# A change to a kernel

A Trainium2 kernel in Tile for eight cores. Each change is traced through the code before it is run; then its result is given, and at the end why.

## The reference

~~~python
import numpy as np
import jax
import jax.numpy as jnp
def _softmax(x, axis=-1):
    return jax.nn.softmax(x, axis=axis)
def _gelu(x):
    return jax.nn.gelu(x, approximate=True)
def _silu(x):
    return jax.nn.silu(x)
def _sigmoid(x):
    return jax.nn.sigmoid(x)
def _layernorm(x, axis=-1, eps=1e-05):
    m = jnp.mean(x, axis=axis, keepdims=True)
    v = jnp.var(x, axis=axis, keepdims=True)
    return (x - m) / jnp.sqrt(v + eps)
def _scatter_add(tgt, idx, src, axis=0):
    return tgt.at[idx].add(src)
def _segment_sum(src, seg, n):
    return jax.ops.segment_sum(src, seg, n)
kernel_name = 'mk_cond_seq_d1_seqx_r2_440f1b'
def setup_float32(seed: int=0):
    np.random.seed(seed)
    _w = jnp.asarray
    def _rec_inputs():
        import jax
        import jax.numpy as jnp
        _rk = jax.random.key(0)
        x = 1.648e-05 + 1 * jax.random.normal(jax.random.fold_in(_rk, 1), (8, 512, 576), jnp.float32)
        _lenS = 512 - jax.random.randint(jax.random.fold_in(_rk, 7), (8,), 0, max(1, 512 // 4) + 1, jnp.int32)
        _lenS2 = 512 - jax.random.randint(jax.random.fold_in(_rk, 8), (8,), 0, max(1, 512 // 4) + 1, jnp.int32)
        cond_1152 = 0.00914911 + 1.00357 * jax.random.normal(jax.random.fold_in(_rk, 11), (8, 576), jnp.float32)
        return (x, cond_1152)
    x, cond_1152 = _rec_inputs()
    def _L0_cond_setup():
        import math
        import jax, jax.numpy as jnp
        import numpy as np
        B, T, D = (8, 512, 576)
        H = 16
        E = 4
        EPS = 1e-06
        def _layer_norm(x):
            mu = jnp.mean(x, axis=-1, keepdims=True)
            var = jnp.mean(jnp.square(x - mu), axis=-1, keepdims=True)
            return (x - mu) * jax.lax.rsqrt(var + EPS)
        def _modulate(x, shift, scale):
            return x * (1.0 + scale) + shift
        def _attention(y, qkv_w, qkv_b, out_w, out_b):
            b, t, d = y.shape
            hd = d // H
            qkv = y @ qkv_w + qkv_b
            q, k, v = jnp.split(qkv, 3, axis=-1)
            q = q.reshape(b, t, H, hd).transpose(0, 2, 1, 3)
            k = k.reshape(b, t, H, hd).transpose(0, 2, 1, 3)
            v = v.reshape(b, t, H, hd).transpose(0, 2, 1, 3)
            scores = jnp.einsum('bhqd,bhkd->bhqk', q, k) / math.sqrt(hd)
            attn = jax.nn.softmax(scores, axis=-1)
            out = jnp.einsum('bhqk,bhkd->bhqd', attn, v)
            out = out.transpose(0, 2, 1, 3).reshape(b, t, d)
            return out @ out_w + out_b
        key = jax.random.key(0)
        ks = jax.random.split(key, 12)
        std = 0.02
        return {'x': jax.random.normal(ks[0], (B, T, D), dtype=jnp.float32), 'c': jax.random.normal(ks[1], (B, D), dtype=jnp.float32), 'qkv_w': jax.random.normal(ks[2], (D, 3 * D), dtype=jnp.float32) * std, 'qkv_b': jnp.zeros((3 * D,), dtype=jnp.float32), 'out_w': jax.random.normal(ks[3], (D, D), dtype=jnp.float32) * std, 'out_b': jnp.zeros((D,), dtype=jnp.float32), 'w1': jax.random.normal(ks[4], (D, E * D), dtype=jnp.float32) * std, 'b1': jnp.zeros((E * D,), dtype=jnp.float32), 'w2': jax.random.normal(ks[5], (E * D, D), dtype=jnp.float32) * std, 'b2': jnp.zeros((D,), dtype=jnp.float32), 'ada_w': jax.random.normal(ks[6], (D, 6 * D), dtype=jnp.float32) * std, 'ada_b': jnp.zeros((6 * D,), dtype=jnp.float32)}
    _L0_cond_all = _L0_cond_setup()
    _L0_cond_in = {k: v for k, v in _L0_cond_all.items() if k in ('qkv_w', 'qkv_b', 'out_w', 'out_b', 'w1', 'b1', 'w2', 'b2', 'ada_w', 'ada_b')}
    del _L0_cond_all
    return {'x': x, 'cond_1152': cond_1152, 'L0_cond_qkv_w': _L0_cond_in['qkv_w'], 'L0_cond_qkv_b': _L0_cond_in['qkv_b'], 'L0_cond_out_w': _L0_cond_in['out_w'], 'L0_cond_out_b': _L0_cond_in['out_b'], 'L0_cond_w1': _L0_cond_in['w1'], 'L0_cond_b1': _L0_cond_in['b1'], 'L0_cond_w2': _L0_cond_in['w2'], 'L0_cond_b2': _L0_cond_in['b2'], 'L0_cond_ada_w': _L0_cond_in['ada_w'], 'L0_cond_ada_b': _L0_cond_in['ada_b']}
def reference_float32(x, cond_1152, L0_cond_qkv_w, L0_cond_qkv_b, L0_cond_out_w, L0_cond_out_b, L0_cond_w1, L0_cond_b1, L0_cond_w2, L0_cond_b2, L0_cond_ada_w, L0_cond_ada_b):
    import jax
    import jax.numpy as jnp
    def _L0_cond_ref(x, c, qkv_w, qkv_b, out_w, out_b, w1, b1, w2, b2, ada_w, ada_b):
        import math
        import jax, jax.numpy as jnp
        import numpy as np
        B, T, D = (8, 512, 576)
        H = 16
        E = 4
        EPS = 1e-06
        def _layer_norm(x):
            mu = jnp.mean(x, axis=-1, keepdims=True)
            var = jnp.mean(jnp.square(x - mu), axis=-1, keepdims=True)
            return (x - mu) * jax.lax.rsqrt(var + EPS)
        def _modulate(x, shift, scale):
            return x * (1.0 + scale) + shift
        def _attention(y, qkv_w, qkv_b, out_w, out_b):
            b, t, d = y.shape
            hd = d // H
            qkv = y @ qkv_w + qkv_b
            q, k, v = jnp.split(qkv, 3, axis=-1)
            q = q.reshape(b, t, H, hd).transpose(0, 2, 1, 3)
            k = k.reshape(b, t, H, hd).transpose(0, 2, 1, 3)
            v = v.reshape(b, t, H, hd).transpose(0, 2, 1, 3)
            scores = jnp.einsum('bhqd,bhkd->bhqk', q, k) / math.sqrt(hd)
            attn = jax.nn.softmax(scores, axis=-1)
            out = jnp.einsum('bhqk,bhkd->bhqd', attn, v)
            out = out.transpose(0, 2, 1, 3).reshape(b, t, d)
            return out @ out_w + out_b
        mods = (jax.nn.silu(c) @ ada_w + ada_b)[:, None, :]
        m0, m1, m2, m3, m4, m5 = jnp.split(mods, 6, axis=-1)
        y = _modulate(_layer_norm(x), m0, m1)
        x = x + m2 * _attention(y, qkv_w, qkv_b, out_w, out_b)
        y = _modulate(_layer_norm(x), m3, m4)
        y = jax.nn.gelu(y @ w1 + b1, approximate=True)
        x = x + m5 * (y @ w2 + b2)
        return x
    x = _L0_cond_ref(x, cond_1152, L0_cond_qkv_w, L0_cond_qkv_b, L0_cond_out_w, L0_cond_out_b, L0_cond_w1, L0_cond_b1, L0_cond_w2, L0_cond_b2, L0_cond_ada_w, L0_cond_ada_b)
    return x
_drawn_inputs = setup_float32
def setup_float32(seed=0):
    import zlib
    import numpy as np
    out = dict(_drawn_inputs(seed))
    spreads = {'L0_cond_qkv_b': (0.0, 0.574),
     'L0_cond_out_b': (0.0, 0.1),
     'L0_cond_b1': (0.0, 0.452),
     'L0_cond_b2': (0.0, 0.286),
     'L0_cond_ada_b': (0.0, 0.1)}
    factors = {}
    for name, (base, spread) in spreads.items():
        noise = np.random.default_rng([zlib.crc32(name.encode()), seed]).standard_normal(out[name].shape)
        drawn = base * np.exp(spread * noise) if base else spread * noise
        out[name] = jnp.asarray(drawn.astype(out[name].dtype))
    for name, factor in factors.items():
        out[name] = (out[name] * factor).astype(out[name].dtype)
    return out
def setup_inputs():
    return {k: jnp.asarray(v).astype(jnp.bfloat16) for k, v in setup_float32(0).items()}
def reference(**inputs):
    out = reference_float32(**{k: v.astype(jnp.float32) for k, v in inputs.items()})
    return jax.tree.map(lambda v: v.astype(jnp.bfloat16), out)
~~~

## The kernel

This version passes the check below.

~~~python
import contextlib
from concourse import bass, mybir
from concourse.masks import make_identity
from concourse.libnrt import PhysicalAddress
from concourse.replica_groups import get_dma_mask_from_physical, logical_to_physical_core_id
BF = mybir.dt.bfloat16
F32 = mybir.dt.float32
I32 = mybir.dt.int32
AX = mybir.AxisListType.X
ACT = mybir.ActivationFunctionType
ALU = mybir.AluOpType
B, T, D, H, HD, E = 8, 512, 576, 16, 36, 4
F = E * D
EPS = 1e-6
KC = [(112 * i, 112) for i in range(4)] + [(448, 128)]
NT = T // 128
NM = F // 128
LIMIT = 70.0 * 6.0
def input_shard_spec():
    ax = ("core_a", "core_b", "hbm")
    return {"x": (ax, None, None), "cond_1152": (ax, None)}
def kernel(tc, ins, outs):
    nc = tc.nc
    x, c = ins["x"], ins["cond_1152"]
    qkv_w, qkv_b = ins["L0_cond_qkv_w"], ins["L0_cond_qkv_b"]
    out_w, out_b = ins["L0_cond_out_w"], ins["L0_cond_out_b"]
    w1, b1 = ins["L0_cond_w1"], ins["L0_cond_b1"]
    w2, b2 = ins["L0_cond_w2"], ins["L0_cond_b2"]
    ada_w, ada_b = ins["L0_cond_ada_w"], ins["L0_cond_ada_b"]
    out = outs[0]
    def row_ap(src, offset, dims):
        a = src[:].copy()
        return bass.AP(tensor=a.tensor, offset=a.offset + offset, ap=[list(d) for d in dims])
    with (
        tc.sbuf_pool(name="w", bufs=1) as wp,
        tc.sbuf_pool(name="act", bufs=1) as ap_,
        tc.sbuf_pool(name="p", bufs=5) as pp,
        tc.sbuf_pool(name="tmp", bufs=2) as tp,
        contextlib.ExitStack() as banks,
    ):
        def psum(ns, np_):
            banks.close()
            return (
                banks.enter_context(tc.psum_pool(name="ps_s", bufs=ns)),
                banks.enter_context(tc.psum_pool(name="ps_p", bufs=np_)),
            )
        pss, psp = psum(2, 4)
        identf = wp.tile([128, 128], F32, name="identf")
        make_identity(nc, identf[:])
        nc.scalar.preload_act_table_set("natural_log_exp_and_others")
        vec1 = wp.tile([32, 128], BF, name="vec1")
        vec2 = wp.tile([64, 128], BF, name="vec2")
        nc.vector.memset(vec1[:], 0.0)
        nc.vector.memset(vec2[:], 0.0)
        xt = wp.tile([128, NT, D], BF, name="xt")
        ada01 = wp.tile([128, 5, 2 * D], BF, name="ada01", tag="ada01")
        ada25 = wp.tile([128, 5, 4 * D], BF, name="ada25", tag="big")
        wqkv = wp.tile([128, 5, 3 * D], BF, name="wqkv", tag="wqkv")
        wo = wp.tile([128, 5, D], BF, name="wo")
        w1s = wp.tile([128, 5, F], BF, name="w1s")
        w2s = wp.tile([128, NM, D], BF, name="w2s")
        b2r = wp.tile([128, D], BF, name="b2r")
        b25 = wp.tile([128, 2, D], BF, name="b25")
        def load_kc(dst, src, c0, c1, eng, d0=None):
            e0 = c0 if d0 is None else d0
            e1 = e0 + c1 - c0
            eng.dma_start(out=dst[:112, 0:4, e0:e1], in_=src[0:448, c0:c1].rearrange("(k p) c -> p k c", p=112))
            eng.dma_start(out=dst[:, 4, e0:e1], in_=src[448:576, c0:c1])
        xv = x[0].rearrange("(p t) d -> p t d", t=NT)
        nc.sync.dma_start(out=xt[:, 0:2, :], in_=xv[:, 0:2, :])
        nc.scalar.dma_start(out=vec1[10:15, :], in_=row_ap(c, 0, [(112, 5), (1, 128)]))
        nc.sync.dma_start(out=vec1[0:10, :], in_=row_ap(ada_b, 0, [(D, 2), (112, 5), (1, 128)]))
        load_kc(ada01, ada_w, 0, 2 * D, nc.sync)
        nc.sync.dma_start(out=xt[:, 2:4, :], in_=xv[:, 2:4, :])
        for n in range(2):
            nc.gpsimd.dma_start(
                out=vec2[33 + 4 * n : 37 + 4 * n, :].rearrange("j (g d) -> j g d", g=4),
                in_=row_ap(qkv_b, n * D, [(144, 4), (36, 4), (1, 32)]),
            )
        qb = wp.tile([33, 2 * D], BF, name="qb")
        nc.gpsimd.dma_start(out=qb[32:33, :], in_=row_ap(qkv_b, 0, [(2 * D, 1), (1, 2 * D)]))
        nc.gpsimd.dma_start(out=vec2[0:18, :], in_=row_ap(b1, 0, [(128, NM), (1, 128)]))
        nc.gpsimd.dma_start(out=vec2[18:23, :], in_=row_ap(qkv_b, 2 * D, [(112, 5), (1, 128)]))
        nc.gpsimd.dma_start(out=vec2[44:64, :], in_=row_ap(ada_b, 2 * D, [(D, 4), (112, 5), (1, 128)]))
        for c0, c1 in ((0, 288), (D, D + 288), (288, D), (D + 288, 2 * D), (2 * D, 3 * D)):
            load_kc(wqkv, qkv_w, c0, c1, nc.sync)
        load_kc(ada25, ada_w, 2 * D, 6 * D, nc.sync, 0)
        nc.sync.dma_start(out=b25[:], in_=row_ap(ada_b, 2 * D, [(0, 128), (3 * D, 2), (1, D)]))
        load_kc(wo, out_w, 0, D, nc.sync)
        nc.sync.dma_start(out=wo[112:113, 0, :], in_=row_ap(out_b, 0, [(D, 1), (1, D)]))
        nc.sync.dma_start(out=b2r[:], in_=row_ap(b2, 0, [(0, 128), (1, D)]))
        nc.sync.dma_start(out=w2s[:], in_=w2[:, :].rearrange("(k p) c -> p k c", p=128))
        load_kc(w1s, w1, 0, F, nc.sync)
        ident = wp.tile([128, 128], BF, name="ident")
        gm = wp.tile([128, 4], F32, name="gm")
        jm = wp.tile([128, 4], F32, name="jm")
        sm = wp.tile([128, 4], F32, name="sm")
        qm = wp.tile([128, 1], F32, name="qm")
        perm = wp.tile([128, 128], BF, name="perm")
        ones = wp.tile([128, 1], F32, name="ones")
        nhalf = wp.tile([128, 1], F32, name="nhalf")
        epsb = wp.tile([128, 1], F32, name="epsb")
        vT1 = wp.tile([128, 32], F32, name="vT1")
        vT2 = wp.tile([128, 64], F32, name="vT2")
        yT = ap_.tile([128, 5, T], BF, name="yT", tag="yT")
        qT = ap_.tile([128, 5, T], BF, name="qT", tag="qT")
        kT = ap_.tile([128, 8, T], BF, name="kT", tag="kT")
        V = ap_.tile([128, NT, H, HD + 1], BF, name="V", tag="V")
        qam = wp.tile([128, 5], F32, name="qam")
        kam = wp.tile([128, 5], F32, name="kam")
        wx = wp.tile([128, 5, 128], BF, name="wx")
        xb = ap_.tile([128, NT, D], F32, name="xb")
        scb = wp.tile([128, 5, 128], BF, name="scb")
        b2m = wp.tile([128, D], F32, name="b2m")
        attn = ap_.tile([128, NT, H, HD], BF, name="attn")
        atn = attn[:].rearrange("p t h d -> p t (h d)")
        x2 = ap_.tile([128, NT, D], F32, name="x2")
        aT = ap_.tile([128, 5, T], BF, name="aT")
        y2T = ap_.tile([128, 5, T], BF, name="y2T", tag="yT")
        ET = mybir.EngineType
        order = lambda: tc.manual_schedule(engines={ET.PE, ET.Activation, ET.DVE, ET.Pool})
        def mods_mm(name, pair, ka, kb, ps=None):
            if ps is None:
                ps = psp.tile([128, 10], F32, name=name + "_ps", tag="p")
            for kk in range(ka, kb):
                kn = KC[kk][1]
                for n, m in enumerate(pair):
                    for ci, (c0, _) in enumerate(KC):
                        src = ada01 if m < 2 else ada25
                        col = (m if m < 2 else m - 2) * D + c0
                        nc.tensor.matmul(
                            ps[:, n * 5 + ci : n * 5 + ci + 1],
                            src[:kn, kk, col : col + 128],
                            sc[:kn, kk : kk + 1],
                            start=kk == 0 and n == 0 and ci == 0,
                            stop=kk == 4,
                            skip_group_check=True,
                        )
            return ps
        def mods_add(name, ps, bias):
            r = wp.tile([128, 10], F32, name=name)
            nc.vector.tensor_add(r[:], ps[:], bias)
            nc.vector.tensor_scalar_add(r[:, 5:10], r[:, 5:10], 1.0)
            return r
        def mods_row(r, n, hf):
            ps = psp.tile([128, 288], F32, name="mrow_ps", tag="p")
            sl = slice(hf * 288, hf * 288 + 288)
            for kk, (k0, kn) in enumerate(KC):
                c0 = 3 * n * D + hf * 288
                nc.tensor.matmul(ps[:], scb[:kn, kk, :], ada25[:kn, kk, c0 : c0 + 288], start=kk == 0, stop=kk == 4)
            nc.vector.tensor_add(r[:, sl], ps[:], b25[:, n, sl])
        def ln_stats(src, name):
            st = tp.tile([128, 2, 6], F32, name=name + "_st")
            for hf in range(2):
                nc.vector.bn_stats(st[:, hf, :], src[:, hf * 288 : hf * 288 + 288])
            mv = tp.tile([128, 2], F32, name=name + "_mv")
            nc.vector.bn_aggr(mv[:], st[:])
            return mv
        def ln_norm(src, t, mv, rs, name):
            xn = ap_.tile([128, D], BF, name=f"{name}_xn{t}", tag=f"xn{t}")
            nc.vector.tensor_scalar(xn[:], src, mv[:, 0:1], rs[:], ALU.subtract, ALU.mult)
            return xn
        def affine(eng, dst, src, mul, add):
            if eng == 0:
                nc.vector.tensor_scalar(dst, src, mul, add, ALU.mult, ALU.add)
            else:
                nc.scalar.activation(dst, src, ACT.Identity, bias=add, scale=mul)
        with order():
            nc.gpsimd.memset(ones[:], 1.0)
            nc.gpsimd.memset(nhalf[:], -0.5)
            nc.gpsimd.memset(epsb[:], EPS)
            for n in range(2):
                nc.gpsimd.tensor_copy(
                    vec2[32:33, :].rearrange("p (g n j d) -> p n g j d", g=4, n=2, j=4)[:, n],
                    qb[32:33, n * D : n * D + D].rearrange("p (j g d) -> p g j d", j=4, g=4)[:, :, :, 32:36],
                )
            nc.vector.tensor_copy(ident[:], identf[:])
            nc.vector.reduce_sum(gm[:], identf[:].rearrange("p (g r) -> p g r", g=4), axis=AX)
            for j in range(4):
                nc.vector.reduce_sum(jm[:, j : j + 1], identf[:].rearrange("p (g r) -> p g r", g=4)[:, :, 4 * j : 4 * j + 4], axis=mybir.AxisListType.XY)
            nc.vector.reduce_sum(sm[:], identf[:].rearrange("p (g r) -> p r g", g=4)[:, 16:20, :], axis=AX)
            nc.vector.reduce_sum(qm[:], jm[:], axis=AX)
            mvs, rss, xns = [], [], []
            ypair = [[None, None], [None, None]]
            def ln1_a(t):
                mv = ln_stats(xt[:, t, :], f"ln1{t}")
                lv = tp.tile([128, 1], F32, name=f"lv{t}")
                nc.scalar.activation(lv[:], mv[:, 1:2], ACT.Ln, bias=epsb[:])
                rs = tp.tile([128, 1], F32, name=f"rs{t}")
                nc.scalar.activation(rs[:], lv[:], ACT.Exp, scale=-0.5)
                mvs.append(mv)
                rss.append(rs)
            def ln1_b(t):
                xn = ln_norm(xt[:, t, :], t, mvs[t], rss[t], "ln1")
                if t % 2 == 0:
                    ypair[t // 2] = [psp.tile([128, 4, 256], BF, name=f"yps{t}{j}", tag="p") for j in range(2)]
                for kk, (k0, kn) in enumerate(KC):
                    nc.tensor.transpose(ypair[t // 2][kk % 2][:kn, kk // 2, t % 2 * 128 : t % 2 * 128 + 128], xn[:, k0 : k0 + kn], ident[:])
            v_ps = psp.tile([128, 32], BF, name="v_ps", tag="p")
            nc.tensor.transpose(v_ps[:], vec1[:], ident[:32, :32])
            def y_evac(half):
                for kk, (k0, kn) in enumerate(KC):
                    affine(kk % 2, yT[:kn, kk, half * 256 : half * 256 + 256], ypair[half][kk % 2][:kn, kk // 2, :], m01[:kn, 5 + kk : 6 + kk], m01[:kn, kk : kk + 1])
            ln1_a(0)
            ln1_a(1)
            nc.vector.tensor_copy(vT1[:], v_ps[:])
            cT = vT1[:, 10:15]
            sig = wp.tile([128, 5], F32, name="sig")
            nc.scalar.activation(sig[:], cT, ACT.Exp, scale=-1.0)
            ln1_b(0)
            nc.vector.tensor_scalar_add(sig[:], sig[:], 1.0)
            nc.vector.reciprocal(sig[:], sig[:])
            sc = wp.tile([128, 5], BF, name="sc")
            nc.vector.tensor_mul(sc[:], sig[:], cT)
            ln1_b(1)
            m01 = mods_add("m01", mods_mm("m01", (0, 1), 0, 5), vT1[:, 0:10])
            y_evac(0)
            def heads_mm(ps, col, kk, cols):
                kn = KC[kk][1]
                for g in range(4):
                    c0 = col + HD * g
                    nc.tensor.matmul(ps[32 * g : 32 * g + 32, cols], wqkv[:kn, kk, c0 : c0 + 32], yT[:kn, kk, cols], start=kk == 0, stop=kk == 4)
            def qk_half(half, cols, pss_):
                for kk in range(5):
                    for col, ps in zip(cols, pss_):
                        heads_mm(ps, col, kk, slice(half * 256, half * 256 + 256))
            qps = pss.tile([128, 2, T], F32, name="qps", tag="s")
            kps = pss.tile([128, 2, T], F32, name="kps", tag="s")
            qps = [qps[:, j, :] for j in range(2)]
            kps = [kps[:, j, :] for j in range(2)]
            qk_half(0, (0, 144), qps)
            ln1_a(2)
            ln1_a(3)
            qk_half(0, (D, D + 144), kps)
            ln1_b(2)
            ln1_b(3)
            y_evac(1)
            qk_half(1, (0, 144), qps)
            qk_half(1, (D, D + 144), kps)
            v2_ps = psp.tile([128, 64], BF, name="v2_ps", tag="p")
            nc.tensor.transpose(v2_ps[:], vec2[:], ident[:64, :64])
            nc.vector.tensor_copy(vT2[:], v2_ps[:])
            nc.gpsimd.memset(perm[:], 0.0)
            pv4 = perm[:].rearrange("p (g r) -> p g r", g=4)
            nc.gpsimd.tensor_copy(pv4[:, :, 0:16], identf[:].rearrange("p (g r) -> p g r", g=4)[:, :, 16:32])
            for n in range(2):
                for kk, (k0, kn) in enumerate(KC):
                    nc.gpsimd.tensor_copy(
                        wx[:kn, kk, :].rearrange("p (g n j d) -> p n g j d", g=4, n=2, j=4)[:, n],
                        wqkv[:kn, kk, n * D : n * D + D].rearrange("p (j g d) -> p g j d", j=4, g=4)[:, :, :, 32:36],
                    )
            nc.gpsimd.memset(V[:, :, :, HD : HD + 1], 1.0)
            nc.gpsimd.tensor_copy(scb[:], sc[:].unsqueeze(2).broadcast_to([128, 5, 128]))
            nc.gpsimd.memset(aT[96:128, 0, :], 1.0)
            def proj(lhs_of):
                ps = psp.tile([128, T], F32, name="proj", tag="p")
                for kk, (k0, kn) in enumerate(KC):
                    nc.tensor.matmul(ps[:], lhs_of(kk, kn), yT[:kn, kk, :], start=kk == 0, stop=kk == 4)
                return ps
            def heads_proj(col):
                ps = psp.tile([128, T], F32, name="hproj", tag="p")
                for kk in range(5):
                    heads_mm(ps, col, kk, slice(0, T))
                return ps
            def absmax(dst, src, eng=nc.vector):
                eng.tensor_reduce(dst, src, AX, ALU.max, apply_absolute_value=True)
            def q_tile(j, ps=None):
                if ps is None:
                    ps = heads_proj(144 * j)
                nc.scalar.activation(qT[:, j, :], ps[:], ACT.Identity, bias=vT2[:, 33 + j : 34 + j])
                absmax(qam[:, j : j + 1], qT[:, j, :])
            def k_tile(j, ps=None):
                if ps is None:
                    ps = heads_proj(D + 144 * j)
                nc.scalar.activation(kT[:, j, :], ps[:], ACT.Identity, bias=vT2[:, 37 + j : 38 + j])
                absmax(kam[:, j : j + 1], kT[:, j, :])
            ex = wp.tile([128, T], BF, name="ex")
            kx = wp.tile([128, T], BF, name="kx")
            def extras():
                ps = proj(lambda kk, kn: wx[:kn, kk, :])
                nc.scalar.activation(ex[:], ps[:], ACT.Identity, bias=vT2[:, 32:33])
                nc.vector.tensor_scalar_mul(qT[:, 4, :], ex[:], qm[:])
            def extras_k():
                ps = psp.tile([128, T], F32, name="kxps", tag="p")
                nc.tensor.matmul(ps[:], perm[:], ex[:], start=True, stop=True)
                nc.vector.tensor_copy(kx[:], ps[:])
            def v_tile(t, hf):
                ps = psp.tile([128, 288], F32, name="vps", tag="p")
                for kk, (k0, kn) in enumerate(KC):
                    c0 = 2 * D + hf * 288
                    nc.tensor.matmul(ps[:], yT[:kn, kk, t * 128 : t * 128 + 128], wqkv[:kn, kk, c0 : c0 + 288], start=kk == 0, stop=kk == 4)
                dst, src = V[:, t, 8 * hf : 8 * hf + 8, 0:HD], ps[:].rearrange("p (h d) -> p h d", d=HD)
                if hf == 0 or t < 2:
                    nc.scalar.copy(dst, src)
                else:
                    nc.vector.tensor_copy(dst, src)
            q_tile(0, qps[0])
            q_tile(1, qps[1])
            k_tile(0, kps[0])
            k_tile(1, kps[1])
            q_tile(2)
            k_tile(2)
            q_tile(3)
            k_tile(3)
            with tc.block():
                tc.mark_branch_hint_location("guard", hint=0, engines=[ET.PE])
            extras()
            v_tile(0, 0)
            extras_k()
            absmax(qam[:, 4:5], qT[:, 4, :])
            absmax(kam[:, 4:5], kx[:])
            qk = wp.tile([128, 5], F32, name="qk")
            nc.vector.tensor_mul(qk[:], qam[:], kam[:])
            qkx = wp.tile([128, 4], F32, name="qkx")
            nc.vector.tensor_scalar_mul(qkx[:], jm[:], qk[:, 4:5])
            nc.vector.tensor_add(qkx[:], qkx[:], qk[:, 0:4])
            qkm = wp.tile([128, 4, 4], F32, name="qkm")
            nc.vector.tensor_mul(
                qkm[:], qkx[:].unsqueeze(1).broadcast_to([128, 4, 4]), gm[:].unsqueeze(2).broadcast_to([128, 4, 4])
            )
            for j in range(4):
                nc.vector.tensor_scalar(kT[:, 4 + j, :], kx[:], jm[:, j : j + 1], sm[:, j : j + 1], ALU.mult, ALU.add)
            v_tile(1, 0)
            v_tile(2, 0)
            v_tile(3, 0)
            bound_ps = psp.tile([1, 16], F32, name="bound_ps", tag="p")
            nc.tensor.matmul(bound_ps[:], ones[:], qkm[:].rearrange("p g j -> p (g j)"), start=True, stop=True)
            bound = wp.tile([1, 1], F32, name="bound")
            nc.vector.reduce_max(bound[:], bound_ps[:], axis=AX)
            safe = wp.tile([1, 1], I32, name="safe")
            nc.vector.tensor_scalar(safe[:], bound[:], LIMIT, None, ALU.is_le)
            v_tile(0, 1)
            v_tile(1, 1)
            safe_r = nc.values_load(
                safe[:], engines=[ET.PE, ET.DVE], min_val=0, max_val=1,
                skip_runtime_bounds_check_because="a comparison gives 0 or 1",
            )
            with tc.If(safe_r < 1, label="guard"):
                mx = tp.tile([128, 128], BF, name="mx")
                nc.vector.memset(mx[:], 0.0)
                for qt in range(NT):
                    sl = slice(qt * 128, qt * 128 + 128)
                    for j in range(4):
                        for g in range(4):
                            gs = slice(32 * g, 32 * g + 32)
                            ps = psp.tile([128, T], F32, name="srow", tag="p")
                            nc.tensor.matmul(ps[:], qT[gs, j, sl], kT[gs, j, :], start=True, stop=False)
                            nc.tensor.matmul(ps[:], qT[gs, 4, sl], kT[gs, 4 + j, :], start=False, stop=True)
                            col = 32 * g + 16 + j
                            nc.vector.tensor_reduce(mx[:, col : col + 1], ps[:], AX, ALU.max, negate=True)
                    mps = psp.tile([128, 128], BF, name="mps", tag="p")
                    nc.tensor.transpose(mps[:], mx[:], ident[:])
                    nc.vector.tensor_add(qT[:, 4, sl], qT[:, 4, sl], mps[:])
        m2 = wp.tile([128, D], BF, name="m2")
        m5 = wp.tile([128, D], BF, name="m5")
        hT = wp.tile([128, NM, T], BF, name="hT", tag="big")
        fin = ap_.tile([128, NT, D], BF, name="fin", tag="V")
        rA = wp.tile([128, 2, 7, D], BF, name="rA", tag="wqkv")
        rB = ap_.tile([128, 7, D], BF, name="rB", tag="kT")
        rC = wp.tile([128, 7, D], BF, name="rC", tag="ada01")
        recv = [rA[:, 0], rA[:, 1], rB, rC]
        def scores(j, half, kp):
            P = pp.tile([128, 4, 2, 256], BF, name="P")
            ss = [pss.tile([128, 2, 2, 256], F32, name="s") for _ in range(2)]
            qs = slice(half * 256, half * 256 + 256)
            for k2 in range(2):
                ks = slice((2 * kp + k2) * 128, (2 * kp + k2) * 128 + 128)
                for kj, qj in ((j, j), (4 + j, 4)):
                    for g in range(4):
                        gs = slice(32 * g, 32 * g + 32)
                        nc.tensor.matmul(ss[g // 2][:, g % 2, k2, :], kT[gs, kj, ks], qT[gs, qj, qs], start=qj == j, stop=qj == 4)
            for pr in range(2):
                nc.scalar.activation(P[:, 2 * pr : 2 * pr + 2], ss[pr][:], ACT.Exp, scale=1.0 / 6.0)
            return P
        def pv(u, half, Ps):
            o = psp.tile([128, 2, 2, HD + 1], F32, name="o", tag="p")
            for hh in range(2):
                for qt in range(2):
                    for kt in range(NT):
                        P = Ps[kt // 2]
                        nc.tensor.matmul(o[:, qt, hh, :], P[:, 2 * (u % 2) + hh, kt % 2, qt * 128 : qt * 128 + 128], V[:, kt, 2 * u + hh, :], start=kt == 0, stop=kt == 3)
            rz = tp.tile([128, 2, 2, 1], F32, name="rz")
            nc.vector.reciprocal(rz[:], o[:, :, :, HD : HD + 1])
            nc.vector.tensor_mul(attn[:, 2 * half : 2 * half + 2, 2 * u : 2 * u + 2, :], o[:, :, :, 0:HD], rz[:].broadcast_to([128, 2, 2, HD]))
        def attn_T(half, kks):
            for kk in kks:
                k0, kn = KC[kk]
                ps = psp.tile([128, 256], BF, name="aps", tag="p")
                for j in range(2):
                    nc.tensor.transpose(ps[:kn, j * 128 : j * 128 + 128], atn[:, 2 * half + j, k0 : k0 + kn], ident[:])
                nc.vector.tensor_scalar_add(aT[:kn, kk, half * 256 : half * 256 + 256], ps[:kn, :], vT2[:kn, 18 + kk : 19 + kk])
        def out_proj(t, hf):
            ps = psp.tile([128, 288], F32, name="ops", tag="p")
            sl = slice(hf * 288, hf * 288 + 288)
            for kk, (k0, kn) in enumerate(KC):
                rn = kn + 1 if kk == 0 else kn
                nc.tensor.matmul(ps[:], aT[:rn, kk, t * 128 : t * 128 + 128], wo[:rn, kk, sl], start=kk == 0, stop=kk == 4)
            nc.vector.tensor_add(x2[:, t, sl], ps[:], xt[:, t, sl])
        xn2 = {}
        def ln2a(t):
            mv = ln_stats(x2[:, t, :], f"ln2{t}")
            rs = tp.tile([128, 1], F32, name=f"rs{t}")
            nc.gpsimd.tensor_scalar_add(rs[:], mv[:, 1:2], EPS)
            nc.gpsimd.tensor_tensor(rs[:], rs[:], nhalf[:], ALU.pow)
            xn2[t] = (mv, rs)
        def ln2b(t):
            mv, rs = xn2[t]
            xn2[t] = ln_norm(x2[:, t, :], t, mv, rs, "ln2")
        def res2(t):
            nc.gpsimd.tensor_add(xb[:, t, :], x2[:, t, :], b2m[:])
        def y2_T(half, kks):
            for kk in kks:
                k0, kn = KC[kk]
                ps = psp.tile([128, 256], BF, name="yps2", tag="p")
                for j in range(2):
                    nc.tensor.transpose(ps[:kn, j * 128 : j * 128 + 128], xn2[2 * half + j][:, k0 : k0 + kn], ident[:])
                affine(0, y2T[:kn, kk, half * 256 : half * 256 + 256], ps[:kn, :], m34[:kn, 5 + kk : 6 + kk], m34[:kn, kk : kk + 1])
        def w1_tile(half, j):
            mts = range(4 * j, min(4 * j + 4, NM))
            cs = slice(half * 256, half * 256 + 256)
            ps = pss.tile([128, 4, 256], F32, name="hps", tag="s")
            for mt in mts:
                for kk, (k0, kn) in enumerate(KC):
                    nc.tensor.matmul(ps[:, mt % 4, :], w1s[:kn, kk, mt * 128 : mt * 128 + 128], y2T[:kn, kk, cs], start=kk == 0, stop=kk == 4)
            for mt in mts:
                nc.scalar.activation(hT[:, mt, cs], ps[:, mt % 4, :], ACT.Gelu_apprx_tanh, bias=vT2[:, mt : mt + 1])
        COLS = [[(0, 288), (288, 288)]] * 3 + [[(0, 288), (288, 288)]]
        def w2_tile(t, c0, cn):
            sl = slice(c0, c0 + cn)
            ps = psp.tile([128, cn], F32, name="fps", tag="p")
            for mt in range(NM):
                nc.tensor.matmul(ps[:], hT[:, mt, t * 128 : t * 128 + 128], w2s[:, mt, sl], start=mt == 0, stop=mt == NM - 1)
            nc.vector.tensor_add(fin[:, t, sl], ps[:], xb[:, t, sl])
        def scale_wo():
            for kk, (k0, kn) in enumerate(KC):
                rn = kn + 1 if kk == 0 else kn
                nc.vector.tensor_mul(wo[:rn, kk, :], wo[:rn, kk, :], m2[:rn, :])
        def scale_w2(a, b, eng=nc.vector):
            for mt in range(a, b):
                eng.tensor_mul(w2s[:, mt, :], w2s[:, mt, :], m5[:])
        def fill(step):
            nonlocal m34, mps
            if step < 2:
                mods_row(m5, 1, step)
            elif step < 4:
                mods_row(m2, 0, step - 2)
            elif step < 6:
                v_tile(step - 2, 1)
            if step == 2:
                nc.gpsimd.tensor_mul(b2m[:], m5[:], b2r[:])
                scale_w2(7, 18, nc.gpsimd)
            if step == 4:
                scale_wo()
            if 5 <= step < 12:
                scale_w2(step - 5, step - 4)
            if step == 6:
                mps = mods_mm("m34", (3, 4), 0, 2)
            if step == 7:
                mods_mm("m34", (3, 4), 2, 4, mps)
                attn_T(0, (0,))
            if step == 8:
                m34 = mods_add("m34", mods_mm("m34", (3, 4), 4, 5, mps), vT2[:, 49:59])
                attn_T(0, (1, 2))
            if step == 9:
                attn_T(0, (3,))
            if step == 10:
                attn_T(0, (4,))
                out_proj(0, 0)
            if step == 11:
                out_proj(0, 1)
                ln2a(0)
            if step == 12:
                out_proj(1, 0)
            if step == 13:
                out_proj(1, 1)
                ln2a(1)
                ln2b(0)
                attn_T(1, (0,))
            if step == 14:
                ln2b(1)
                res2(0)
                res2(1)
                attn_T(1, (1,))
            if step == 15:
                y2_T(0, (0, 1, 2, 3, 4))
        m34 = mps = None
        pss, psp = psum(3, 2)
        with order():
            prev = Ps = None
            for step in range(16):
                half, j, kp = step // 8, step // 2 % 4, step % 2
                if kp == 0:
                    prev, Ps = Ps, []
                Ps.append(scores(j, half, kp))
                fill(step)
                if prev is not None:
                    pj, ph = (j - 1, half) if j else (3, half - 1)
                    pv(2 * pj + kp, ph, prev)
        pss, psp = psum(2, 4)
        with order():
            pv(6, 1, Ps)
            attn_T(1, (2,))
            w1_tile(0, 0)
            pv(7, 1, Ps)
            w1_tile(0, 1)
            attn_T(1, (3, 4))
            w1_tile(0, 2)
            out_proj(2, 0)
            out_proj(2, 1)
            ln2a(2)
            out_proj(3, 0)
            out_proj(3, 1)
            ln2a(3)
            ln2b(2)
            ln2b(3)
            res2(2)
            res2(3)
            w1_tile(0, 3)
            w1_tile(0, 4)
            for c0, cn in COLS[0]:
                w2_tile(0, c0, cn)
            y2_T(1, (0, 1, 2, 3, 4))
            for t in range(1, 4):
                if t == 2:
                    for j in range(5):
                        w1_tile(1, j)
                for c0, cn in COLS[t]:
                    w2_tile(t, c0, cn)
        ov = out.rearrange("b (p t) d -> b p t d", t=NT)
        pieces = [(0, 0, D), (1, 0, D)] + [(t, c0, cn) for t in (2, 3) for c0, cn in COLS[t]]
        with tc.collective(replica_groups=[list(range(8))], shared_outs=[rA[:], rB[:], rC[:]], sems=len(pieces)) as cc:
            for arm in tc.SwitchCoreId([ET.Pool, ET.SP], n=128):
                r = arm.logical % 8
                tgt = PhysicalAddress.from_phys(logical_to_physical_core_id(arm.logical - r), arm.pa.node_id)
                mask_ = get_dma_mask_from_physical(arm.pa.phys, tgt.phys)
                if r == 0:
                    cc.wait_entry_barrier(synchronizes=[])
                    n = 0
                    for s in range(1, 8):
                        sp = logical_to_physical_core_id(arm.logical + s)
                        n += bin(get_dma_mask_from_physical(sp, arm.pa.phys)).count("1")
                for i, (t, c0, cn) in enumerate(pieces):
                    cs = slice(c0, c0 + cn)
                    if r:
                        cc.remote_dma(recv[t][:, r - 1, cs], fin[:, t, cs], remote_sem=cc.sems[i], pid=tgt.pnc, routing_id=tgt.rid, dma_engine_mask=mask_)
                    else:
                        cc.wait_inc(cc.sems[i], n, acquire=[recv[t][:, :, cs]])
                        nc.sync.dma_start(out=ov[0, :, t, cs], in_=fin[:, t, cs])
                        nc.sync.dma_start(out=ov[1:8, :, t, cs].rearrange("b p d -> p b d"), in_=recv[t][:, :, cs])
~~~

## The check

Each version is built for the chip and then run in the instruction-level simulator with its race detector on. The run must end, and the outputs must be finite and agree with the reference within bounds. A version can fail by a data race, a semaphore race, a deadlock, NaN or inf, wrong values, a read of memory that it has not written, or a refusal by the build. The simulator fills memory that was never written with NaN and refuses most reads of bytes that still belong to an earlier tile. Tile gives a tile its slot at its first write; tiles of one tag take their slots in the order in which the code first writes them, while other ready work may be reordered; a deadlock over slots is found when the kernel is built.

## Change 1, to the kernel above

~~~diff
--- before.py
+++ after.py
@@ -298,17 +298,16 @@
             q_tile(1, qps[1])
             k_tile(0, kps[0])
             k_tile(1, kps[1])
+            extras()
             q_tile(2)
+            extras_k()
             k_tile(2)
+            absmax(qam[:, 4:5], qT[:, 4, :])
+            absmax(kam[:, 4:5], kx[:])
             q_tile(3)
             k_tile(3)
             with tc.block():
                 tc.mark_branch_hint_location("guard", hint=0, engines=[ET.PE])
-            extras()
-            v_tile(0, 0)
-            extras_k()
-            absmax(qam[:, 4:5], qT[:, 4, :])
-            absmax(kam[:, 4:5], kx[:])
             qk = wp.tile([128, 5], F32, name="qk")
             nc.vector.tensor_mul(qk[:], qam[:], kam[:])
             qkx = wp.tile([128, 4], F32, name="qkx")
@@ -318,8 +317,7 @@
             nc.vector.tensor_mul(
                 qkm[:], qkx[:].unsqueeze(1).broadcast_to([128, 4, 4]), gm[:].unsqueeze(2).broadcast_to([128, 4, 4])
             )
-            for j in range(4):
-                nc.vector.tensor_scalar(kT[:, 4 + j, :], kx[:], jm[:, j : j + 1], sm[:, j : j + 1], ALU.mult, ALU.add)
+            v_tile(0, 0)
             v_tile(1, 0)
             v_tile(2, 0)
             v_tile(3, 0)
@@ -331,6 +329,8 @@
             nc.vector.tensor_scalar(safe[:], bound[:], LIMIT, None, ALU.is_le)
             v_tile(0, 1)
             v_tile(1, 1)
+            for j in range(4):
+                nc.vector.tensor_scalar(kT[:, 4 + j, :], kx[:], jm[:, j : j + 1], sm[:, j : j + 1], ALU.mult, ALU.add)
             safe_r = nc.values_load(
                 safe[:], engines=[ET.PE, ET.DVE], min_val=0, max_val=1,
                 skip_runtime_bounds_check_because="a comparison gives 0 or 1",
@@ -383,12 +383,14 @@
             nc.vector.reciprocal(rz[:], o[:, :, :, HD : HD + 1])
             nc.vector.tensor_mul(attn[:, 2 * half : 2 * half + 2, 2 * u : 2 * u + 2, :], o[:, :, :, 0:HD], rz[:].broadcast_to([128, 2, 2, HD]))
         def attn_T(half, kks):
-            for kk in kks:
+            ps = psp.tile([128, 4, 256], BF, name="aps", tag="p")
+            for n, kk in enumerate(kks):
                 k0, kn = KC[kk]
-                ps = psp.tile([128, 256], BF, name="aps", tag="p")
                 for j in range(2):
-                    nc.tensor.transpose(ps[:kn, j * 128 : j * 128 + 128], atn[:, 2 * half + j, k0 : k0 + kn], ident[:])
-                nc.vector.tensor_scalar_add(aT[:kn, kk, half * 256 : half * 256 + 256], ps[:kn, :], vT2[:kn, 18 + kk : 19 + kk])
+                    nc.tensor.transpose(ps[:kn, n, j * 128 : j * 128 + 128], atn[:, 2 * half + j, k0 : k0 + kn], ident[:])
+            for n, kk in enumerate(kks):
+                kn = KC[kk][1]
+                nc.vector.tensor_scalar_add(aT[:kn, kk, half * 256 : half * 256 + 256], ps[:kn, n, :], vT2[:kn, 18 + kk : 19 + kk])
         def out_proj(t, hf):
             ps = psp.tile([128, 288], F32, name="ops", tag="p")
             sl = slice(hf * 288, hf * 288 + 288)
@@ -409,12 +411,14 @@
         def res2(t):
             nc.gpsimd.tensor_add(xb[:, t, :], x2[:, t, :], b2m[:])
         def y2_T(half, kks):
-            for kk in kks:
+            ps = psp.tile([128, 4, 256], BF, name="yps2", tag="p")
+            for n, kk in enumerate(kks):
                 k0, kn = KC[kk]
-                ps = psp.tile([128, 256], BF, name="yps2", tag="p")
                 for j in range(2):
-                    nc.tensor.transpose(ps[:kn, j * 128 : j * 128 + 128], xn2[2 * half + j][:, k0 : k0 + kn], ident[:])
-                affine(0, y2T[:kn, kk, half * 256 : half * 256 + 256], ps[:kn, :], m34[:kn, 5 + kk : 6 + kk], m34[:kn, kk : kk + 1])
+                    nc.tensor.transpose(ps[:kn, n, j * 128 : j * 128 + 128], xn2[2 * half + j][:, k0 : k0 + kn], ident[:])
+            for n, kk in enumerate(kks):
+                kn = KC[kk][1]
+                affine(0, y2T[:kn, kk, half * 256 : half * 256 + 256], ps[:kn, n, :], m34[:kn, 5 + kk : 6 + kk], m34[:kn, kk : kk + 1])
         def w1_tile(half, j):
             mts = range(4 * j, min(4 * j + 4, NM))
             cs = slice(half * 256, half * 256 + 256)
@@ -431,58 +435,59 @@
             for mt in range(NM):
                 nc.tensor.matmul(ps[:], hT[:, mt, t * 128 : t * 128 + 128], w2s[:, mt, sl], start=mt == 0, stop=mt == NM - 1)
             nc.vector.tensor_add(fin[:, t, sl], ps[:], xb[:, t, sl])
-        def scale_wo():
-            for kk, (k0, kn) in enumerate(KC):
-                rn = kn + 1 if kk == 0 else kn
-                nc.vector.tensor_mul(wo[:rn, kk, :], wo[:rn, kk, :], m2[:rn, :])
+        def scale_wo(kk):
+            rn = KC[kk][1] + (1 if kk == 0 else 0)
+            nc.vector.tensor_mul(wo[:rn, kk, :], wo[:rn, kk, :], m2[:rn, :])
         def scale_w2(a, b, eng=nc.vector):
             for mt in range(a, b):
                 eng.tensor_mul(w2s[:, mt, :], w2s[:, mt, :], m5[:])
         def fill(step):
-            nonlocal m34, mps
+            nonlocal m34
             if step < 2:
                 mods_row(m5, 1, step)
             elif step < 4:
                 mods_row(m2, 0, step - 2)
             elif step < 6:
                 v_tile(step - 2, 1)
+            elif step == 6:
+                m34 = mods_add("m34", mods_mm("m34", (3, 4), 0, 5), vT2[:, 49:59])
+            elif step == 7:
+                attn_T(0, (0, 1))
+            elif step == 8:
+                attn_T(0, (2,))
+            elif step == 9:
+                attn_T(0, (3,))
+            elif step == 10:
+                attn_T(0, (4,))
+            elif step == 11:
+                out_proj(0, 1)
+            elif step == 12:
+                out_proj(1, 1)
+            elif step == 14:
+                attn_T(1, (0, 1))
+            elif step == 15:
+                y2_T(0, (0, 1, 2))
+        def post(step):
             if step == 2:
                 nc.gpsimd.tensor_mul(b2m[:], m5[:], b2r[:])
                 scale_w2(7, 18, nc.gpsimd)
-            if step == 4:
-                scale_wo()
-            if 5 <= step < 12:
-                scale_w2(step - 5, step - 4)
-            if step == 6:
-                mps = mods_mm("m34", (3, 4), 0, 2)
-            if step == 7:
-                mods_mm("m34", (3, 4), 2, 4, mps)
-                attn_T(0, (0,))
-            if step == 8:
-                m34 = mods_add("m34", mods_mm("m34", (3, 4), 4, 5, mps), vT2[:, 49:59])
-                attn_T(0, (1, 2))
-            if step == 9:
-                attn_T(0, (3,))
+            if 4 <= step < 9:
+                scale_wo(step - 4)
+            if step in (3, 4, 6, 8, 9, 13, 14):
+                k = (3, 4, 6, 8, 9, 13, 14).index(step)
+                scale_w2(k, k + 1)
             if step == 10:
-                attn_T(0, (4,))
                 out_proj(0, 0)
             if step == 11:
-                out_proj(0, 1)
+                out_proj(1, 0)
                 ln2a(0)
             if step == 12:
-                out_proj(1, 0)
-            if step == 13:
-                out_proj(1, 1)
                 ln2a(1)
                 ln2b(0)
-                attn_T(1, (0,))
-            if step == 14:
+            if step == 13:
                 ln2b(1)
                 res2(0)
                 res2(1)
-                attn_T(1, (1,))
-            if step == 15:
-                y2_T(0, (0, 1, 2, 3, 4))
         m34 = mps = None
         pss, psp = psum(3, 2)
         with order():
@@ -496,8 +501,10 @@
                 if prev is not None:
                     pj, ph = (j - 1, half) if j else (3, half - 1)
                     pv(2 * pj + kp, ph, prev)
+                post(step)
         pss, psp = psum(2, 4)
         with order():
+            y2_T(0, (3, 4))
             pv(6, 1, Ps)
             attn_T(1, (2,))
             w1_tile(0, 0)
@@ -519,7 +526,8 @@
             w1_tile(0, 4)
             for c0, cn in COLS[0]:
                 w2_tile(0, c0, cn)
-            y2_T(1, (0, 1, 2, 3, 4))
+            y2_T(1, (0, 1, 2))
+            y2_T(1, (3, 4))
             for t in range(1, 4):
                 if t == 2:
                     for j in range(5):
~~~

### Trace

**Step 1. The diff, hunk by hunk.**
- Setup: `extras()`, `extras_k()` and the two `absmax` calls on `qam[:, 4:5]` and `kam[:, 4:5]` move up among the q/k tiles. `v_tile(0, 0)` moves after `qkm`. The `kT[:, 4 + j, :]` writes move to just before `values_load`.
- `attn_T`: one PSUM tile `[128, 4, 256]` BF per call, tag `p`. All transposes come first, then all evacuations, indexed by `n`.
- `y2_T`: the same form.
- `scale_wo` takes one `kk`. `fill` is redistributed, and a new `post(step)` runs after `pv`.
- Tail: `y2_T(0, (3, 4))` opens the last phase, and the second-half `y2_T` is split 3 + 2.

**Step 2. Setup: does `extras()` read something not yet written?** It reads `wx`, `yT`, `vT2[:, 32:33]` and `qm`. The `wx` copies on Pool, `tensor_copy(vT2[:], v2_ps[:])` and `reduce_sum(qm...)` all stand above `q_tile(0, qps[0])`, and both halves of `yT` come from `y_evac(0)` and `y_evac(1)`. `extras_k` reads `perm` (memset and copy above) and `ex`, written by `extras`. `absmax` then reads `qT[:, 4, :]` and `kx[:]`, both already written in code order. `nc.vector.tensor_mul(qk[:], qam[:], kam[:])` needs columns 0..4. Columns 0..3 come from the q/k tiles and column 4 from the moved calls, all earlier.

**Step 3. The late `kT[:, 4 + j, :]` writes.** Who reads them first? The guard body's matmul reads `kT[gs, 4 + j, :]`, and `scores` reads `kT[gs, kj, ks]` with `kj = 4 + j`. Both follow `values_load`, which follows the four writes. Between the old and new place nothing rewrites `kx`, `jm` or `sm`. `bound` depends on `qkm` only, so the guard's value is unchanged.

**Step 4. Slots of tag `p` in setup (4 bufs).** Under the manual order, a cycle needs a tile whose last read comes after the first write of the tile four later. `proj`, `kxps`, `hproj` and `vps` are each filled and then evacuated before the next is filled. `v_tile(0, 0)` obeys this at its new place too. No cycle.

**Step 5. Shape and bank of the new transposes.** 4 × 256 × 2 B = 2048 B, exactly one bank. The largest `n` used is 2 (`y2_T` with three chunks), inside 4. Do several transposes into one bank harm each other? The Trainium skill, in its PSUM page, says a transpose of 2-byte elements never accumulates and clears only bits, not data. It also says each element lands at its own address when runs are even and 4-byte aligned. The runs here are 128 elements starting at byte n·512 or n·512 + 256, so both conditions hold. The written rows `:kn` are exactly the rows read, so with kn = 112 the rows 112..127 are never touched.

**Step 6. Could the vector engine read the bank while TensorE writes it?** Within a call, evacuations follow every transpose on the same tile, and the framework orders same-bank accesses of two engines on one tensor. The next call takes another tile, and reusing a slot waits for the previous tile's release. Closed.

**Step 7. Are the heads ready for each `attn_T`?** `fill` runs before `pv` in each step. `pv(u, 0)` runs at step u + 2, and `pv(u, 1)` at step u + 10 for u = 0..5. Each u covers heads 2u and 2u + 1, 36 columns each.
- Chunk 0, columns 0..111: heads 0..3, u ≤ 1.
- Chunk 1, 112..223: up to head 6, u ≤ 3. Step 7 has u ≤ 4 done.
- Chunk 2, 224..335: head 9, u ≤ 4. Step 8 has u ≤ 5 done.
- Chunk 3, 336..447: head 12, u ≤ 6. `pv(6, 0)` is at step 8 and the transpose at step 9.
- Chunk 4: head 15, u = 7. `pv(7, 0)` is at step 9 and the transpose at step 10.

In the second half, chunks 0 and 1 at step 14 need u ≤ 3, and `pv(3, 1)` is at step 13. The tail's chunk 2 needs u ≤ 4 (step 14). Chunks 3 and 4 follow `pv(6, 1)` and `pv(7, 1)`. The tightest case, chunk 3 of half 0, holds by one step.

**Step 8. `out_proj` and the weight scaling.** `scale_wo(step - 4)` at posts 4..8 covers kk 0..4. `m2` is filled at fills 2 and 3, so it exists by then. The first `out_proj` is at post 10. Row 112 of `wo` is still scaled, since `rn` is 113 for kk = 0, and row 112 of `aT` holds 1.0 from the memset, because evacuation writes only `:112`. `scale_w2` on the vector engine gives k = 0..6, one per listed step, and Pool does 7..17: 18 blocks, each once. `m5` is complete after fill 1. No block of `w2s` is skipped or doubled before the first `w2_tile`.

**Step 9. Layer norm chain.** x2 row block 0: `(0,0)` at post 10 and `(0,1)` at fill 11, then `ln2a(0)` at post 11. Block 1: `(1,0)` at post 11 after `fill(11)`, `(1,1)` at fill 12, then `ln2a(1)` at post 12. `ln2b(0)` is at post 12 and `ln2b(1)` at post 13, each after its `ln2a`. `res2` at post 13 reads `b2m`, written at post 2. `y2_T(0, (0, 1, 2))` at fill 15 finds both `xn2` entries already replaced by tiles.

**Step 10. `m34`.** `fill(6)` does all five kk in one call with `ps=None`, so a tile is allocated and `start` is true only for the first matmul. Other columns find cleared bits and overwrite, then add for kk = 1..4. `nonlocal m34` binds the name set by `m34 = mps = None`, and the removed `mps` is no longer used in `fill`.

**Step 11. Slots in the main loop (3 score slots, 2 `p` slots).** Banks: 3 × 2 + 2 = 8. Every `p` tile (fill's, `o`, post's `ops`) is evacuated before the next is first written. The old `mps` that stayed open over steps 6 to 8 is gone, so pressure falls. No deadlock appears.

**Step 12. Shared SBUF tags.** `y2T` takes the slot of `yT`, whose last read is `v_tile(3, 1)` at step 5, and the first write of `y2T` is at step 15. `hT` takes the slot of `ada25`, last read at fill 6; `w1_tile` is in the tail. `fin` takes `V`'s slot after `pv(7, 1)`. All hold.

**Step 13. Tail.** `y2_T(0, (3, 4))` runs in the new `psum(2, 4)` (4 + 4 banks) and precedes `w1_tile(0, 0)`, which reads all five chunks. For half 1, chunks 0..2 and 3..4 are done before `w1_tile(1, j)` at t = 2. `ln2b(2)` and `ln2b(3)` come earlier. The collective section is not altered.

**Step 14. Weighing.** No fault was found. The riskiest access is `attn_T(0, (3,))` at step 9, reading head 12 written only one step earlier; the call `pv(2 * pj + kp, ph, prev)` at step 8 closes it. Next is the shared transpose bank, closed by the non-accumulating aligned transposes. The forecast is that the version will pass.

Verdict before the run: it passes the check (chance of passing: 93 in 100).

### Result

The version passed the check.

## Why change 1 passed

A near version produced NaN or inf:

~~~text
concourse.bass_interp.WorkerFailure: Worker process crashed during simulation: 1 (exit code 1), 2 (exit code 1), 3 (exit code 1), 4 (exit code 1), 5 (exit code 1), 6 (exit code 1), 7 (exit code 1), 8 (exit code 1)
Worker 1 raised bass_rust.NonfiniteError: aps_1691 has 2048 nan elements, 7.142857142857142%
(The other workers' errors are in this exception's `raised`, and on stderr.)
~~~

From that version to this one:

~~~diff
--- before.py
+++ after.py
@@ -464,5 +464,5 @@
             elif step == 12:
                 out_proj(1, 1)
-            elif step == 13:
+            elif step == 14:
                 attn_T(1, (0, 1))
             elif step == 15:
~~~

The weak point is the order inside one step: `fill(step)` runs before `pv(2 * pj + kp, ph, prev)`, so a transpose in `fill` sees only heads from earlier steps. In half 1, chunk 1 is columns 112 to 223. Its last eight, 216 to 223, belong to head 6, and `pv(3, 1)` at step 13 writes heads 6 and 7. `elif step == 14:` with `attn_T(1, (0, 1))` therefore reads them one step after their write.

The near version has `elif step == 13:`. There `pv` has reached only u = 2, so heads 0 to 5 and columns 0 to 215 exist. The dependency tracking cannot order a read after a write that the code issues later, so `attn` is read unwritten and holds NaN. Eight transposed rows times 256 columns are 2048 elements, and 112 × 256 = 28672, of which 2048 is 7.142857 %. This matches the count and the percentage given for `aps_1691`; the denominator likely marks the evacuation read of `ps[:kn, n, :]` for chunk 1.

The rule comes from the code's order; the NaN fill is the check's.

The trace in hindsight. Step 7 decided it: it placed `pv(3, 1)` at step 13 and the half 1 transposes of chunks 0 and 1 at step 14. Its phrase "The tightest case, chunk 3 of half 0" is false. Three cases tie at one step: chunk 3 of half 0 (written at step 8, read at 9), chunk 4 of half 0 (9, 10) and chunk 1 of half 1 (13, 14). Step 14 repeats that choice, naming `attn_T(0, (3,))` as riskiest, while the near version broke in half 1. The pass settles, for the simulator, the doubts on slots, the shared transpose bank and the moved setup reads; a chip run is not run.

To carry over. When transposes are moved between steps of a software pipeline whose filler work precedes the step's own producer, list for each column chunk the last head it overlaps and check that this head was written in an earlier step.
